# A change to a kernel

A Trainium2 kernel in raw Bass. Each change is traced through the code before it is run; then its result is given, and at the end why.

## The reference

~~~python
import numpy as np
import jax
import jax.numpy as jnp
def _softmax(x, axis=-1):
    return jax.nn.softmax(x, axis=axis)
def _gelu(x):
    return jax.nn.gelu(x, approximate=True)
def _silu(x):
    return jax.nn.silu(x)
def _sigmoid(x):
    return jax.nn.sigmoid(x)
def _layernorm(x, axis=-1, eps=1e-05):
    m = jnp.mean(x, axis=axis, keepdims=True)
    v = jnp.var(x, axis=axis, keepdims=True)
    return (x - m) / jnp.sqrt(v + eps)
def _scatter_add(tgt, idx, src, axis=0):
    return tgt.at[idx].add(src)
def _segment_sum(src, seg, n):
    return jax.ops.segment_sum(src, seg, n)
kernel_name = 'mk_adaln_d1_jaxref_r8_06bfbe'
def setup_inputs(seed: int=0):
    np.random.seed(seed)
    _w = jnp.asarray
    def _L0_attn_setup():
        import jax, jax.numpy as jnp
        import numpy as np
        B, S, HID = (2, 256, 128)
        NH, NKV, D = (16, 4, 64)
        SCALE = 1.0 / np.sqrt(D).astype(np.float32)
        SOFTCAP = 30.0
        WINDOW = 128
        NEG = -1e+30
        key = jax.random.key(seed)
        kx, kq, kk, kv, ko = jax.random.split(key, 5)
        std = 0.02
        return {'x': jax.random.normal(kx, (B, S, HID), jnp.float32), 'Wq': jax.random.normal(kq, (NH * D, HID), jnp.float32) * std, 'Wk': jax.random.normal(kk, (NKV * D, HID), jnp.float32) * std, 'Wv': jax.random.normal(kv, (NKV * D, HID), jnp.float32) * std, 'Wo': jax.random.normal(ko, (HID, NH * D), jnp.float32) * std}
    _L0_attn_in = _L0_attn_setup()
    def _L0_ffn_setup():
        import jax, jax.numpy as jnp
        import numpy as np
        def _moe_forward(x, Wg, W1, b1, W2, b2):
            B, S, H = x.shape
            E = Wg.shape[1]
            tokens = x.reshape(-1, H)
            T = tokens.shape[0]
            C = -(-T // E)
            logits = tokens @ Wg
            gates = jax.nn.softmax(logits, axis=-1)
            idx = jnp.argmax(gates, axis=1)
            mask1 = jax.nn.one_hot(idx, E, dtype=gates.dtype)
            locations1 = jnp.cumsum(mask1, axis=0) - 1.0
            mask1 = mask1 * (locations1 < C).astype(gates.dtype)
            loc_s = jnp.sum(locations1 * mask1, axis=1).astype(jnp.int32)
            gates1 = jnp.sum(gates * mask1, axis=1)
            loc_oh = jax.nn.one_hot(loc_s, C, dtype=gates.dtype)
            dispatch = mask1[:, :, None] * loc_oh[:, None, :]
            combine = gates1[:, None, None] * dispatch
            expert_in = jnp.einsum('tec,th->ech', dispatch, tokens)
            hidden = jax.nn.relu(jnp.einsum('ech,ehf->ecf', expert_in, W1) + b1[:, None, :])
            expert_out = jnp.einsum('ecf,efh->ech', hidden, W2) + b2[:, None, :]
            out = jnp.einsum('tec,ech->th', combine, expert_out)
            return out.reshape(B, S, H)
        key = jax.random.key(seed)
        ks = jax.random.split(key, 6)
        B, S, H, F, E = (4, 256, 128, 512, 8)
        x = jax.random.normal(ks[0], (B, S, H), dtype=jnp.float32)
        Wg = jax.random.normal(ks[1], (H, E), dtype=jnp.float32) * (1.0 / np.sqrt(H))
        W1 = jax.random.normal(ks[2], (E, H, F), dtype=jnp.float32) * (1.0 / np.sqrt(H))
        b1 = jnp.zeros((E, F), dtype=jnp.float32)
        W2 = jax.random.normal(ks[3], (E, F, H), dtype=jnp.float32) * (1.0 / np.sqrt(F))
        b2 = jnp.zeros((E, H), dtype=jnp.float32)
        return {'x': x, 'Wg': Wg, 'W1': W1, 'b1': b1, 'W2': W2, 'b2': b2}
    _L0_ffn_in = _L0_ffn_setup()
    _L0_c = _w((lambda *s: np.random.randn(*s).astype(np.float32) * 0.05)(4, 128))
    _L0_wmod = _w((lambda *s: np.random.randn(*s).astype(np.float32) * 0.05)(128, 6 * 128) * 128 ** (-0.5))
    _d = {'L0_attn_x': _L0_attn_in['x'], 'L0_attn_Wq': _L0_attn_in['Wq'], 'L0_attn_Wk': _L0_attn_in['Wk'], 'L0_attn_Wv': _L0_attn_in['Wv'], 'L0_attn_Wo': _L0_attn_in['Wo'], 'L0_ffn_Wg': _L0_ffn_in['Wg'], 'L0_ffn_W1': _L0_ffn_in['W1'], 'L0_ffn_b1': _L0_ffn_in['b1'], 'L0_ffn_W2': _L0_ffn_in['W2'], 'L0_ffn_b2': _L0_ffn_in['b2'], 'L0_c': _L0_c, 'L0_wmod': _L0_wmod}
    _x0 = _d['L0_attn_x']
    _d['L0_attn_x'] = jax.random.normal(jax.random.fold_in(jax.random.key(seed), 1), (4, 1024, 128), dtype=_x0.dtype)
    del _x0
    return _d
def reference(L0_attn_x, L0_attn_Wq, L0_attn_Wk, L0_attn_Wv, L0_attn_Wo, L0_ffn_Wg, L0_ffn_W1, L0_ffn_b1, L0_ffn_W2, L0_ffn_b2, L0_c, L0_wmod):
    def _L0_attn_ref(x, Wq, Wk, Wv, Wo):
        import jax, jax.numpy as jnp
        import numpy as np
        B, S, HID = (2, 256, 128)
        NH, NKV, D = (16, 4, 64)
        SCALE = 1.0 / np.sqrt(D).astype(np.float32)
        SOFTCAP = 30.0
        WINDOW = 128
        NEG = -1e+30
        b, s, _ = x.shape
        n_rep = NH // NKV
        q = (x @ Wq.T).reshape(b, s, NH, D)
        k = (x @ Wk.T).reshape(b, s, NKV, D)
        v = (x @ Wv.T).reshape(b, s, NKV, D)
        k = jnp.repeat(k, n_rep, axis=2)
        v = jnp.repeat(v, n_rep, axis=2)
        scores = jnp.einsum('bqhd,bkhd->bhqk', q, k) * SCALE
        scores = SOFTCAP * jnp.tanh(scores / SOFTCAP)
        i = jnp.arange(s)[:, None]
        j = jnp.arange(s)[None, :]
        mask = (j <= i) & (j > i - WINDOW)
        scores = jnp.where(mask, scores, NEG)
        p = jax.nn.softmax(scores, axis=-1)
        o = jnp.einsum('bhqk,bkhd->bqhd', p, v).reshape(b, s, NH * D)
        return o @ Wo.T
    def _L0_ffn_ref(x, Wg, W1, b1, W2, b2):
        import jax, jax.numpy as jnp
        import numpy as np
        def _moe_forward(x, Wg, W1, b1, W2, b2):
            B, S, H = x.shape
            E = Wg.shape[1]
            tokens = x.reshape(-1, H)
            T = tokens.shape[0]
            C = -(-T // E)
            logits = tokens @ Wg
            gates = jax.nn.softmax(logits, axis=-1)
            idx = jnp.argmax(gates, axis=1)
            mask1 = jax.nn.one_hot(idx, E, dtype=gates.dtype)
            locations1 = jnp.cumsum(mask1, axis=0) - 1.0
            mask1 = mask1 * (locations1 < C).astype(gates.dtype)
            loc_s = jnp.sum(locations1 * mask1, axis=1).astype(jnp.int32)
            gates1 = jnp.sum(gates * mask1, axis=1)
            loc_oh = jax.nn.one_hot(loc_s, C, dtype=gates.dtype)
            dispatch = mask1[:, :, None] * loc_oh[:, None, :]
            combine = gates1[:, None, None] * dispatch
            expert_in = jnp.einsum('tec,th->ech', dispatch, tokens)
            hidden = jax.nn.relu(jnp.einsum('ech,ehf->ecf', expert_in, W1) + b1[:, None, :])
            expert_out = jnp.einsum('ecf,efh->ech', hidden, W2) + b2[:, None, :]
            out = jnp.einsum('tec,ech->th', combine, expert_out)
            return out.reshape(B, S, H)
        return _moe_forward(x, Wg, W1, b1, W2, b2)
    x = L0_attn_x
    mod = (_silu(L0_c) @ L0_wmod).reshape(L0_c.shape[0], 6, 1, -1)
    sa, ca, ga, sb, cb, gb = (mod[:, 0], mod[:, 1], mod[:, 2], mod[:, 3], mod[:, 4], mod[:, 5])
    ga = (2 * (ga >= 0) - 1) * jnp.maximum(jnp.abs(ga), 0.25)
    gb = (2 * (gb >= 0) - 1) * jnp.maximum(jnp.abs(gb), 0.25)
    h = _layernorm(x, axis=-1) * (1 + ca) + sa
    x = x + ga * _L0_attn_ref(h, L0_attn_Wq, L0_attn_Wk, L0_attn_Wv, L0_attn_Wo)
    h = _layernorm(x, axis=-1) * (1 + cb) + sb
    x = x + gb * _L0_ffn_ref(h, L0_ffn_Wg, L0_ffn_W1, L0_ffn_b1, L0_ffn_W2, L0_ffn_b2)
    return x
_drawn_inputs = setup_inputs
def setup_inputs(seed=0):
    import zlib
    import numpy as np
    out = dict(_drawn_inputs(seed))
    spreads = {'L0_ffn_b1': (0.0, 0.8), 'L0_ffn_b2': (0.0, 0.8)}
    factors = {'L0_attn_Wq': 8.0, 'L0_attn_Wk': 8.0, 'L0_attn_Wv': 8.0, 'L0_attn_Wo': 8.0}
    for name, (base, spread) in spreads.items():
        noise = np.random.default_rng([zlib.crc32(name.encode()), seed]).standard_normal(out[name].shape)
        drawn = base * np.exp(spread * noise) if base else spread * noise
        out[name] = jnp.asarray(drawn.astype(out[name].dtype))
    for name, factor in factors.items():
        out[name] = (out[name] * factor).astype(out[name].dtype)
    return out
~~~

## The kernel

This version passes the check below. Parts that the changes do not touch are left out, as marked.

~~~python
from contextlib import ExitStack
import numpy as np
import concourse.bass as bass
from concourse import mybir
F32 = mybir.dt.float32
F32R = mybir.dt.float32r
BF16 = mybir.dt.bfloat16
I32 = mybir.dt.int32
U32 = mybir.dt.uint32
ALU = mybir.AluOpType
ACT = mybir.ActivationFunctionType
P = 128
BATCHES = 4
SEQ = 1024
HEADS, KV, D = 16, 4, 64
REP = HEADS // KV
SOFTCAP = 30.0
SCORE_SCALE = 1.0 / (D ** 0.5 * SOFTCAP)
EPS = 1e-5
EXPERTS, FF = 8, 512
FC = FF // P
TOKENS = BATCHES * SEQ
TILES = TOKENS // P
BATCH_TILES = SEQ // P
BLOCKS = TILES // 2
BT = 2 * P
CAP = TOKENS // EXPERTS
ST = CAP // P
HALF = P // 2
B = 32
HALVES = (slice(0, HALF), slice(HALF, P))
ROW_H, ROW_G, ROW_X, ROW_ID, ROW = 0, P, 2 * P, 3 * P, 400
NO_TOKEN = 1 << 20
K_RING, Q_RING, V_RING, VD_RING, VM_RING, P_RING, PAY_RING = 3, 2, 6, 4, 4, 4, 4
LAST = TILES - 1
OF_TILES = ("before", "pv", "sums", "y", "h2", "logits", "count")
HOME = {
    ("columns",): 0, ("rows",): 1,
    ("before", 0, 0): 2, ("before", 0, 1): 2, ("before", 1, 0): 2, ("before", 1, 1): 1,
    ("count", 0): 2, ("count", 1): 1,
    ("h2", 0): 4, ("h2", 1): 4,
# ... lines 42 to 51 left out
def is_tile(t):
    return 0 <= t < TILES
def first(t):
    return t % BATCH_TILES == 0
def later_tiles(t):
    return t - (t + BATCH_TILES - 1) // BATCH_TILES
def mixes(t):
    return t // BATCH_TILES + 1 if t % VM_RING == 0 else t // VM_RING + 1
def merges(t, h):
    return 2 * later_tiles(t) + h + 1
def build(nc, x, wq, wk, wv, wo, wg, w1, b1, w2, b2, c, wmod, out):
    sorted_rows = nc.dram_tensor("sorted_rows", [EXPERTS * TOKENS, ROW], F32, kind="Internal").ap()
    mod_dram = nc.dram_tensor("mod_dram", [BATCHES, 3 * P], F32, kind="Internal").ap()
    ctx = ExitStack()
    with ctx:
        def sb(name, shape, dt=F32):
            return ctx.enter_context(nc.sbuf_tensor(name, shape, dt))
        def pb(name, shape):
            return ctx.enter_context(nc.psum_tensor(name, shape, F32))
        def sem(name):
            return ctx.enter_context(nc.semaphore(name))
        def sems(*names):
            return [sem(n) for n in names]
        x_sb = sb("x_sb", [P, TILES, P])
        Q = sb("Q", [P, Q_RING, 2 * REP, BT])
        K = sb("K", [P, K_RING, 2, BT])
        V = sb("V", [P, V_RING, KV * D])
        VD = sb("VD", [P, VD_RING, KV * D])
        VM = sb("VM", [P, VM_RING, KV * D])
        PR = sb("PR", [P, P_RING, 2 * REP * P])
        PM = sb("PM", [P, P_RING, 2 * REP * P])
        O = sb("O", [P, 2, 2, REP * P])
        OH = sb("OH", [P, 2, 2, REP * P], F32R)
        OL = sb("OL", [P, 2, 2, REP * P], F32R)
        YT = sb("YT", [P, BT])
        sumsT = sb("sumsT", [P, REP * P])
        RS = sb("RS", [P, HEADS])
        R = sb("R", [P, REP * P])
# ... lines 90 to 92 left out
        WqH, WqL = sb("WqH", [P, HEADS * D], F32R), sb("WqL", [P, HEADS * D], F32R)
        WkH, WkL = sb("WkH", [P, KV * D], F32R), sb("WkL", [P, KV * D], F32R)
        WvH, WvL = sb("WvH", [P, KV * D], F32R), sb("WvL", [P, KV * D], F32R)
# ... lines 96 to 98 left out
        cT = sb("cT", [P, BATCHES])
# ... lines 100 to 110 left out
        XN = sb("XN", [P, BT])
        XH, XL = sb("XH", [P, 2, BT], F32R), sb("XL", [P, 2, BT], F32R)
# ... lines 113 to 116 left out
        PAY = sb("PAY", [P, PAY_RING, ROW])
# ... lines 118 to 128 left out
        before = sb("before", [P, P])
# ... lines 130 to 133 left out
        neg_half = sb("neg_half", [P, 2])
        iota8i, iota8 = sb("iota8i", [P, EXPERTS], I32), sb("iota8", [P, EXPERTS])
        tok_id = sb("tok_id", [P, TILES], I32)
        empty_row = PAY[:, PAY_RING - 1, :]
        rows = []
        for wide in (rows_at[:, :], x_sb[:, :, :].rearrange("p a b -> p (a b)"),
                     Q[:, :, :, :].rearrange("p a b c -> p (a b c)"), PR[:, :, :].rearrange("p a b -> p (a b)")):
# ... lines 141 to 145 left out
        w1_sb = w_stage[:, :].rearrange("p (e f) -> p e f", e=EXPERTS)
# ... lines 147 to 150 left out
        done_rows = [at[:, :].rearrange("p (s d) -> p s d", s=ST) for at in (sumsT, R)]
        own = pb("own", [P, 2, REP * P])
        turns = pb("turns", [P, 6, 512])
        x_in = [sem(f"x_in{b}") for b in range(BATCHES)]
        wk_in, wv_in, wq_in, c_in, wmod_in, wo_in, w1_in, b2_in, rest_in, mod_in = sems(
            "wk_in", "wv_in", "wq_in", "c_in", "wmod_in", "wo_in", "w1_in", "b2_in", "rest_in", "mod_in")
        mod_out, empty_in, row_rest_in = sems("mod_out", "empty_in", "row_rest_in")
        pay_out = [sem(f"pay_out{n}") for n in range(PAY_RING)]
        x1_out = [sem(f"x1_out{n}") for n in range(PAY_RING)]
# ... lines 160 to 163 left out
        consts, banks_cleared, c_exped, c_plus, c_inverted, silu_done, columns_done, rows_done, mod_kept, sa_kept, ca_kept = sems(
            "consts", "banks_cleared", "c_exped", "c_plus", "c_inverted", "silu_done", "columns_done", "rows_done", "mod_kept", "sa_kept", "ca_kept")
        cb_kept, sign_done, size_done, gate_half, gates_kept, weights_h, weights_l = sems(
            "cb_kept", "sign_done", "size_done", "gate_half", "gates_kept", "weights_h", "weights_l")
# ... lines 168 to 186 left out
        stage_q = w_stage[:, 0:HEADS * D]
        stage_k = w_stage[:, HEADS * D:(HEADS + KV) * D]
        stage_v = w_stage[:, (HEADS + KV) * D:(HEADS + 2 * KV) * D]
        stage_m = w_stage[:, (HEADS + 2 * KV) * D:(HEADS + 2 * KV) * D + 6 * P]
        stage_o = w_stage[:, EXPERTS * FF - HEADS * D:EXPERTS * FF].rearrange("p (i n) -> p i n", n=P)
        QH = HEADS * D // 2
        split = (
            (WkH[:, :], WkL[:, :], stage_k), (WqH[:, :QH], WqL[:, :QH], stage_q[:, :QH]), (WvH[:, :], WvL[:, :], stage_v),
            (WqH[:, QH:], WqL[:, QH:], stage_q[:, QH:]),
            (WoH[:, REP:, :], WoL[:, REP:, :], stage_o[:, REP:, :]), (WoH[:, :REP, :], WoL[:, :REP, :], stage_o[:, :REP, :]))
        SPLIT_K, SPLIT_Q0, SPLIT_V, SPLIT_Q1, SPLIT_O1, SPLIT_O0 = range(6)
        split_in = (wk_in, wq_in, wv_in, wq_in, wo_in, wo_in)
        CONSTS = 14
        turn_banks = [turns[:, n, :] for n in (0, 1)]
        up_banks = [own[:, 0, :], own[:, 1, :], turns[:, 2, :], turns[:, 3, :]]
        down_banks = [turns[:, n, :] for n in (4, 5)]
        bank = {}
        def program_sp(sp):
            x_v = x.rearrange("(b t p) d -> b p t d", t=BATCH_TILES, p=P)
            sorted_v = sorted_rows.rearrange("(e n p) r -> e p n r", e=EXPERTS, p=P)[:, :, 0:ST, :]
            sp.dma_start(x_sb[:, 0:BATCH_TILES, :], x_v[0]).then_inc(x_in[0], 16)
            sp.dma_start(cT[:, :], c).then_inc(c_in, 16)
            sp.dma_start(stage_m, wmod).then_inc(wmod_in, 16)
            sp.dma_start(stage_k, wk).then_inc(wk_in, 16)
            sp.dma_start(stage_v, wv).then_inc(wv_in, 16)
            sp.dma_start(stage_q, wq).then_inc(wq_in, 16)
            for b in range(1, BATCHES):
                sp.dma_start(x_sb[:, b * BATCH_TILES:(b + 1) * BATCH_TILES, :], x_v[b]).then_inc(x_in[b], 16)
            sp.dma_start(stage_o, wo.rearrange("p (i n) -> p i n", n=P)).then_inc(wo_in, 16)
            sp.dma_start(Wg[:, :], wg).then_inc(rest_in, 16)
            sp.dma_start(b1_col[:, :, :], b1).then_inc(rest_in, 16)
            sp.wait_ge(consts, CONSTS)
            for e in range(EXPERTS):
                sp.dma_start(sorted_v[e], empty_row.unsqueeze(1).to_broadcast([P, ST, ROW])).then_inc(empty_in, 16)
            sp.wait_ge(cb_kept, 1)
            sp.wait_ge(gates_kept, 1)
            sp.dma_start(mod_dram, mod3_flat).then_inc(mod_out, 16)
            sp.wait_ge(mod_out, 16)
            sp.dma_start(mod[:, :, :, :].rearrange("p b j n -> p (b j n)"),
                         mod_dram.rearrange("b n -> (b n)").unsqueeze(0).to_broadcast([P, BATCHES * 3 * P])).then_inc(mod_in, 16)
            sp.wait_ge(weights_l, len(split))
            sp.wait_ge(columns_done, 1)
            sp.wait_ge(rows_done, 1)
            sp.dma_start(w1_sb, w1.rearrange("e h f -> h e f")).then_inc(w1_in, 16)
            def mix_v(t):
                if first(t):
                    return
                sp.wait_ge(v_kept, t // 2 + 1)
                if t >= VM_RING:
                    sp.wait_ge(pv_done, t - VM_RING + 1)
                for half, tile in enumerate((t, t - 1)):
                    sp.dma_start(VM[HALVES[half], t % VM_RING, :], V[HALVES[half], tile % V_RING, :]).then_inc(mixed_in[t % VM_RING], 16)
            def store_x(t):
                r = t % PAY_RING
                sp.wait_ge(x1_done, t + 1)
                sp.dma_start(out[t * P:(t + 1) * P, :], PAY[:, r, ROW_X:ROW_X + P]).then_inc(x1_out[r], 16)
            for e in range(-24, TILES - 14, 2):
                if is_tile(e + 23):
# ... lines 245 to 248 left out
                    store_x(e + 15)
                if is_tile(e + 24):
                    mix_v(e + 24)
            sp.wait_ge(pv_done, TILES)
            sp.dma_start(b2_row, b2.unsqueeze(0).to_broadcast([P, EXPERTS, P])).then_inc(b2_in, 16)
            sp.wait_ge(empty_in, 16 * EXPERTS)
            sp.wait_ge(scored, 2 * TILES)
            for r in range(PAY_RING):
                sp.wait_ge(pay_out[r], 16 * (TILES // PAY_RING))
            for e in range(EXPERTS):
                if e == 0:
                    sp.dma_start(rows[e][:, :, 0:P], sorted_v[e][:, :, 0:P]).then_inc(rows_in[e], 16)
                    sp.dma_start(rows[e][:, :, P:ROW], sorted_v[e][:, :, P:ROW]).then_inc(row_rest_in, 16)
                    sp.wait_ge(oh_done, 2 * TILES)
                    sp.wait_ge(ol_done, 2 * TILES)
# ... lines 264 to 269 left out
        def program_pe(pe):
            freed = [None] * 6
            def take(*use):
                n = HOME[use[0], *(use[1] % 2, *use[2:])] if use[0] in OF_TILES else HOME[use[0], *use[2:]]
                if freed[n] is not None:
                    pe.wait_ge(freed[n][0], freed[n][1])
                bank[use] = turns[:, n, :]
                return n, bank[use]
# ... lines 278 to 284 left out
            def three_passes(dst, wh, wl, xh, xl):
                pe.matmul(dst, wh, xh, start=True, stop=False)
                pe.matmul(dst, wh, xl, start=False, stop=False)
                return pe.matmul(dst, wl, xh, start=False, stop=True)
# ... lines 289 to 335 left out
                def q(a, lo, hi):
                    return Q[HALVES[a], k % Q_RING, h * REP:(h + 1) * REP, j * P + lo:j * P + hi]
                def keys(a, tile, lo, hi):
                    at = tile % 2 * P
                    return K[HALVES[a], tile // 2 % K_RING, h, at + lo:at + hi]
# ... lines 341 to 361 left out
                def out_of(c, x, g):
                    return ps[32 * g:32 * g + 32, c, x * 2 * P:(x + 1) * 2 * P].rearrange("p (r n) -> p r n", n=HALF)
                def probabilities(p, rows, g, c):
                    return p[rows, (2 * t + g // 2) % P_RING, g % 2 * REP * P:(g % 2 + 1) * REP * P].rearrange(
                        "p (r n) -> p r n", n=P)[:, :, HALVES[c]]
# ... lines 367 to 415 left out
            def turn_y(t):
                n, ps = take("y", t)
                pe.wait_ge(yT_kept, t // 2 + 1)
                pe.transpose(ps[:, 0:P], YT[:, t % 2 * P:(t % 2 + 1) * P], ident[:, :]).then_inc(y_turned, 1)
                freed[n] = h2_done, t + 1
            def turn_h2(t):
                n, ps = take("h2", t)
                pe.wait_ge(h2_done, t + 1)
                pe.transpose(ps[:, 0:P], PAY[:, t % PAY_RING, ROW_H:ROW_H + P], ident[:, :]).then_inc(h2_turned, 1)
                freed[n] = h2_kept, t + 1
            def score_experts(t):
                n, ps = take("logits", t)
                pe.wait_ge(h2_kept, t + 1)
                pe.matmul(ps[:, 0:EXPERTS], h2T[:, :], Wg[:, :], start=True, stop=True).then_inc(logits_done, 1)
                freed[n] = l_kept, t + 1
# ... lines 431 to 440 left out
            pe.wait_ge(silu_done, 1)
            pe.wait_ge(wmod_in, 16)
            for j in range(3):
                last = pe.matmul(ps[:, 4 * j:4 * j + BATCHES], stage_m[:, j * P:(j + 1) * P], siluT[:, :], start=True, stop=True)
            last.then_inc(columns_done, 1)
            freed[n] = ga_sized, 1
            n, ps = take("rows")
            pe.matmul(ps[0:BATCHES, 0:3 * P], siluT[:, :], stage_m[:, 3 * P:6 * P], start=True, stop=True).then_inc(rows_done, 1)
            freed[n] = mod_kept, 1
            pe.wait_ge(consts, CONSTS)
            for e in range(-20, TILES - 8, 2):
                if is_tile(e + 10):
# ... lines 453 to 536 left out
        def program_act(act):
            def split_high(i):
                act.wait_ge(split_in[i], 16)
                act.activation(split[i][0], split[i][2], ACT.Copy).then_inc(weights_h, 1)
            def normalise1(t):
                k, j = divmod(t, 2)
                act.wait_ge(shift1_done, k + 1)
                if k:
                    act.wait_ge(x_turned, k)
                act.activation(XN[:, j * P:(j + 1) * P], x_sb[:, t, :], ACT.Identity, bias=shift1[:, t:t + 1],
                               scale=rstd1[:, t:t + 1]).then_inc(normed1, 1)
            def high_x(k):
                b = 2 * k // BATCH_TILES
                act.wait_ge(x_turned, k + 1)
                if k == 0:
                    act.wait_ge(ca_kept, 1)
                if k >= 2:
                    act.wait_ge(v_projected, k - 1)
                    act.wait_ge(k_projected, k - 1)
                    for g in range(KV):
                        act.wait_ge(q_projected[g], k - 1)
                act.activation(XH[:, k % 2, :], bank["x", k][:, 0:BT], ACT.Identity, bias=sa_col[:, b:b + 1],
                               scale=ca_col[:, b:b + 1]).then_inc(xh_done, 1)
            def keep_k(k):
                act.wait_ge(k_projected, k + 1)
                if k >= K_RING:
                    act.wait_ge(scored, 2 * (2 * (k - K_RING) + 2) + 2)
                act.activation(K[:, k % K_RING, :, :], bank["k", k].rearrange("p (c n) -> p c n", c=2), ACT.Copy).then_inc(k_kept, 1)
# ... lines 565 to 570 left out
            def keep_q(k, n):
                act.wait_ge(q_projected[n], k + 1)
                if k >= Q_RING:
                    act.wait_ge(scored, 2 * (2 * (k - Q_RING) + 1) + 2)
                act.activation(Q[:, k % Q_RING, 2 * n:2 * n + 2, :], bank["q", k, n].rearrange("p (c n) -> p c n", c=2),
                               ACT.Copy).then_inc(q_kept[n], 1)
            def weigh(t, h):
                u = 2 * t + h
                if first(t):
                    act.wait_ge(scored, 2 * t + h + 1)
                else:
                    act.wait_ge(merged, merges(t, h))
                if t >= 2:
                    act.wait_ge(pv_done, t - 1)
                    act.wait_ge(summed, t - 1)
                    act.wait_ge(masked, u - 3)
                pr = PR[:, u % P_RING, :]
                act.activation(pr, own[:, :, :].rearrange("p a n -> p (a n)"), ACT.Tanh, scale=SCORE_SCALE).then_inc(tanhed, 1)
            def expose(t, h):
                u = 2 * t + h
                pr = PR[:, u % P_RING, :]
                act.wait_ge(tanhed, u + 1)
                act.activation(pr, pr, ACT.Exp, scale=SOFTCAP).then_inc(exped, 1)
            def high_o(t, c):
                act.wait_ge(scaled, 2 * t + c + 1)
                if t >= 2:
                    act.wait_ge(wo_done, t // 2)
                act.activation(OH[:, t % 2, c, :], O[:, t % 2, c, :], ACT.Copy).then_inc(oh_done, 1)
            def keep_y(k):
# ... lines 600 to 605 left out
                b = 2 * k // BATCH_TILES
                act.activation(YT[:, :], bank["wo", k][:, 0:BT], ACT.Copy, scale=ga_col[:, b:b + 1]).then_inc(yT_kept, 1)
            def keep_h2(t):
                act.wait_ge(h2_turned, t + 1)
                if t:
                    act.wait_ge(logits_done, t)
                act.activation(h2T[:, :], bank["h2", t][:, 0:P], ACT.Copy).then_inc(h2_kept, 1)
            def gate_row(t):
                act.wait_ge(gate_done, t + 1)
                if t == 0:
                    act.wait_ge(mod_in, 16)
                    act.wait_ge(empty_in, 16 * EXPERTS)
                if t >= PAY_RING:
                    act.wait_ge(pay_out[t % PAY_RING], 16 * (t // PAY_RING))
                act.activation(PAY[:, t % PAY_RING, ROW_G:ROW_G + P], mod[:, t // BATCH_TILES, 2, :], ACT.Copy,
                               scale=gate[:, t:t + 1]).then_inc(g_done, 1)
            def exp_gate(t):
                act.wait_ge(neg_done, t + 1)
                if t:
                    act.wait_ge(e_done, t)
                act.activation(e8[:, :], logits[:, t, :], ACT.Exp, bias=neg_top[:, t:t + 1],
                               accum_out=e_sum[:, t:t + 1]).then_inc(e_done, 1)
            act.wait_ge(c_in, 16)
            act.activation(c_e[:, :], cT[:, :], ACT.Exp, scale=-1.0).then_inc(c_exped, 1)
            split_high(SPLIT_K)
            split_high(SPLIT_Q0)
            split_high(SPLIT_V)
            split_high(SPLIT_Q1)
            act.wait_ge(rows_done, 1)
            act.activation(mod3_flat, bank["rows",][0:BATCHES, 0:3 * P], ACT.Copy).then_inc(mod_kept, 1)
            for e in range(-18, TILES - 4, 2):
                if is_tile(e + 10):
                    expose(e + 10, 1)
                if is_tile(e + 9):
                    high_o(e + 9, 0)
                if is_tile(e + 6):
                    keep_h2(e + 6)
                if is_tile(e + 14):
                    high_x(e // 2 + 7)
                if is_tile(e + 12):
                    keep_q(e // 2 + 6, 1)
# ... lines 647 to 666 left out
                    exp_gate(e + 6)
                if is_tile(e + 11):
                    expose(e + 11, 1)
                if is_tile(e + 16):
                    normalise1(e + 16)
                if is_tile(e + 17):
                    normalise1(e + 17)
                if is_tile(e + 12):
                    weigh(e + 12, 0)
# ... lines 676 to 693 left out
            def split_w1(e):
                if e >= 2:
                    act.wait_ge(up_done, FC * (e - 1))
                act.activation(w1H[:, e % 2, :], w1_sb[:, e, :], ACT.Copy).then_inc(w1H_kept, 1)
            def high_rows(e):
                act.wait_ge(rows_turned, e + 1)
                if e >= 2:
                    act.wait_ge(up_done, FC * (e - 1))
                act.activation(xTH[:, e % 2, :], turn_banks[e % 2], ACT.Copy).then_inc(xTH_kept, 1)
            def relu(e):
                if e >= 2:
                    act.wait_ge(down_done, 2 * (e - 1))
                for f in range(FC):
                    act.wait_ge(up_done, FC * e + f + 1)
                    act.activation(hidden[e % 2][:, f, :], up_banks[f], ACT.Relu, bias=b1_col[:, e, f:f + 1]).then_inc(relu_done, 1)
            act.wait_ge(w1_in, 16)
            act.wait_ge(rest_in, 32)
            act.wait_ge(masked, 2 * TILES)
            split_w1(0)
# ... lines 713 to 721 left out
        def program_dve(dve):
            def split_low(i):
                dve.wait_ge(weights_h, i + 1)
                dve.tensor_tensor(split[i][1], split[i][2], split[i][0].bitcast(F32), ALU.subtract).then_inc(weights_l, 1)
            def measure1(t):
                dve.wait_ge(x_in[t // BATCH_TILES], 16)
                if t >= 2:
                    dve.wait_ge(mv1_done, t - 1)
                dve.bn_stats(stats1[:, t % 2, :], x_sb[:, t, :]).then_inc(stats1_done, 1)
            def gather1(t):
                dve.wait_ge(stats1_done, t + 1)
                dve.bn_aggr(mv1[:, t, :], stats1[:, t % 2, :]).then_inc(mv1_done, 1)
            def full_x(k):
                b = 2 * k // BATCH_TILES
                x_ps = bank["x", k][:, 0:BT]
                dve.wait_ge(xh_done, k + 1)
                dve.tensor_scalar(x_ps, x_ps, ca_col[:, b:b + 1], sa_col[:, b:b + 1], ALU.mult, ALU.add).then_inc(xf_done, 1)
            def low_x(k):
                dve.wait_ge(xf_done, k + 1)
                dve.tensor_tensor(XL[:, k % 2, :], bank["x", k][:, 0:BT], XH[:, k % 2, :].bitcast(F32), ALU.subtract).then_inc(xl_done, 1)
# ... lines 742 to 748 left out
            def turn_sums(t):
                dve.wait_ge(summed, t + 1)
                if t:
                    dve.wait_ge(inverted, t)
                dve.transpose(sumsT[:, :], bank["sums", t]).then_inc(sums_turned, 1)
# ... lines 754 to 764 left out
            def scale(t, c):
# ... lines 766 to 771 left out
                dve.tensor_tensor(O[:, t % 2, c, :].rearrange("p (x r n) -> p x r n", x=2, n=HALF),
                                  bank["pv", t][:, c, :].rearrange("p (x r n) -> p x r n", x=2, n=HALF), inverse, ALU.mult).then_inc(scaled, 1)
            def add_x(t):
                r = t % PAY_RING
                dve.wait_ge(y_turned, t + 1)
                if t >= PAY_RING:
                    dve.wait_ge(pay_out[r], 16 * (t // PAY_RING))
                    dve.wait_ge(x1_out[r], 16 * (t // PAY_RING))
                elif t == 0:
                    dve.wait_ge(empty_in, 16 * EXPERTS)
                dve.tensor_tensor(PAY[:, r, ROW_X:ROW_X + P], bank["y", t][:, 0:P], x_sb[:, t, :], ALU.add).then_inc(x1_done, 1)
            def measure2(t):
                dve.wait_ge(x1_done, t + 1)
                if t:
                    dve.wait_ge(mv2_done, t)
                dve.bn_stats(stats2[:, :], PAY[:, t % PAY_RING, ROW_X:ROW_X + P]).then_inc(stats2_done, 1)
            def gather2(t):
                dve.wait_ge(stats2_done, t + 1)
                dve.bn_aggr(mv2[:, t, :], stats2[:, :]).then_inc(mv2_done, 1)
            def normalise2(t):
                dve.wait_ge(rstd2_done, t + 1)
                dve.tensor_scalar(bank["y", t][:, P:2 * P], PAY[:, t % PAY_RING, ROW_X:ROW_X + P], mv2[:, t, 0:1], rstd2[:, t:t + 1],
                                  ALU.subtract, ALU.mult).then_inc(n_done, 1)
# ... lines 795 to 800 left out
            def shift2(t):
                dve.wait_ge(m_done, t + 1)
                dve.tensor_tensor(PAY[:, t % PAY_RING, ROW_H:ROW_H + P], bank["y", t][:, P:2 * P], mod[:, t // BATCH_TILES, 0, :],
                                  ALU.add).then_inc(h2_done, 1)
            def keep_logits(t):
                dve.wait_ge(logits_done, t + 1)
                dve.tensor_copy(logits[:, t, :], bank["logits", t][:, 0:EXPERTS]).then_inc(l_kept, 1)
            def top8(t):
                dve.wait_ge(l_kept, t + 1)
                dve.max(top[:, t, :], logits[:, t, :]).then_inc(top_done, 1)
            def which(t):
                dve.wait_ge(top_done, t + 1)
                dve.max_index(top_at[:, t, :], top[:, t, :], logits[:, t, :]).then_inc(at_done, 1)
            def negate(t):
                dve.wait_ge(top_done, t + 1)
                dve.tensor_scalar(neg_top[:, t:t + 1], top[:, t, 0:1], -1.0, None, ALU.mult).then_inc(neg_done, 1)
            def invert_gate(t):
                dve.wait_ge(e_done, t + 1)
                dve.reciprocal(gate[:, t:t + 1], e_sum[:, t:t + 1]).then_inc(gate_done, 1)
# ... lines 820 to 825 left out
            def prepare_silu():
# ... lines 827 to 830 left out
                dve.wait_ge(c_inverted, 1)
                dve.tensor_tensor(siluT[:, :], cT[:, :], c_r[:, :], ALU.mult).then_inc(silu_done, 1)
            def keep_columns():
                col = bank["columns",]
                dve.wait_ge(columns_done, 1)
                dve.tensor_copy(sa_col[:, :], col[:, 0:BATCHES]).then_inc(sa_kept, 1)
                dve.tensor_scalar(ca_col[:, :], col[:, 4:4 + BATCHES], 1.0, None, ALU.add).then_inc(ca_kept, 1)
                dve.tensor_scalar(ga_sign[:, :], col[:, 8:8 + BATCHES], 0.0, 0.5, ALU.is_ge, ALU.subtract).then_inc(ga_signed, 1)
                dve.tensor_copy(ga_col[:, :], col[:, 8:8 + BATCHES]).then_inc(ga_kept, 1)
                dve.wait_ge(ga_kept, 1)
                dve.scalar_tensor_tensor(ga_size[:, :], ga_col[:, :], -1.0, col[:, 8:8 + BATCHES], ALU.mult, ALU.max).then_inc(ga_sized, 1)
                dve.wait_ge(ga_signed, 1)
                dve.wait_ge(ga_sized, 1)
                dve.scalar_tensor_tensor(ga_size[:, :], ga_size[:, :], 0.25, ga_sign[:, :], ALU.max, ALU.mult).then_inc(ga_half, 1)
                dve.wait_ge(ga_half, 1)
                dve.tensor_scalar(ga_col[:, :], ga_size[:, :], 2.0, None, ALU.mult).then_inc(ga_done, 1)
            def prepare_mod():
                gate_b = mod3[:, 2, :]
                dve.wait_ge(mod_kept, 1)
                dve.tensor_scalar(mod3[:, 1, :], mod3[:, 1, :], 1.0, None, ALU.add).then_inc(cb_kept, 1)
                dve.tensor_scalar(sign_b, gate_b, 0.0, 0.5, ALU.is_ge, ALU.subtract).then_inc(sign_done, 1)
                dve.scalar_tensor_tensor(size_b, gate_b, -1.0, gate_b, ALU.mult, ALU.max).then_inc(size_done, 1)
                dve.wait_ge(sign_done, 1)
                dve.wait_ge(size_done, 1)
                dve.scalar_tensor_tensor(size_b, size_b, 0.25, sign_b, ALU.max, ALU.mult).then_inc(gate_half, 1)
                dve.wait_ge(gate_half, 1)
                dve.tensor_scalar(gate_b, size_b, 2.0, None, ALU.mult).then_inc(gates_kept, 1)
            dve.memset(turns[:, 0:4, :], 0.0).then_inc(banks_cleared, 1)
            prepare_silu()
            for e in range(-24, TILES - 6, 2):
# ... lines 861 to 913 left out
                if e == -16:
                    keep_columns()
                    split_low(SPLIT_K)
                    split_low(SPLIT_Q0)
                    split_low(SPLIT_V)
                    split_low(SPLIT_Q1)
                    prepare_mod()
                if is_tile(e + 16):
                    full_x(e // 2 + 8)
                    low_x(e // 2 + 8)
                if is_tile(e + 9):
                    add_x(e + 9)
                if is_tile(e + 7):
                    invert_gate(e + 7)
# ... lines 928 to 948 left out
            def low_w1(e):
                dve.wait_ge(w1H_kept, e + 1)
                dve.tensor_tensor(w1L[:, e % 2, :], w1_sb[:, e, :], w1H[:, e % 2, :].bitcast(F32), ALU.subtract).then_inc(w1L_kept, 1)
            def low_rows(e):
                dve.wait_ge(xTH_kept, e + 1)
                dve.tensor_tensor(xTL[:, e % 2, :], turn_banks[e % 2], xTH[:, e % 2, :].bitcast(F32), ALU.subtract).then_inc(xTL_kept, 1)
# ... lines 955 to 981 left out
        def program_pool(pool):
            pool.memset(zeros[:, :], 0.0).then_inc(consts, 1)
            pool.memset(ones32[:, :], 1.0).then_inc(consts, 1)
            pool.memset(ones_b[:, :], 1.0).then_inc(consts, 1)
            pool.memset(neg_half[:, :], -0.5).then_inc(consts, 1)
            pool.memset(PAY[:, :, :], 0.0).then_inc(consts, 1)
            pool.wait_ge(consts, 1)
            pool.affine_select(out=ident[:, :], in_=zeros[:, :], compare_op=ALU.not_equal, fill=1.0, base=0,
                               pattern=[[-1, P]], channel_multiplier=1).then_inc(consts, 1)
            pool.affine_select(out=before[:, :], in_=zeros[:, :], compare_op=ALU.is_ge, fill=1.0, base=0,
                               pattern=[[1, P]], channel_multiplier=-1).then_inc(consts, 1)
            pool.affine_select(out=earlier, in_=zeros[:, :], compare_op=ALU.is_ge, fill=1.0, base=0,
                               pattern=[[-1, P]], channel_multiplier=1).then_inc(consts, 1)
            pool.wait_ge(consts, 5)
            pool.memset(empty_row[:, ROW_ID:ROW_ID + 1].bitcast(I32), NO_TOKEN).then_inc(consts, 1)
            pool.iota(iota8i[:, :], pattern=[[1, EXPERTS]], base=0, channel_multiplier=0).then_inc(consts, 1)
            pool.iota(tok_id[:, :], pattern=[[P, TILES]], base=0, channel_multiplier=1).then_inc(consts, 1)
            pool.wait_ge(consts, 10)
            pool.tensor_copy(iota8[:, :], iota8i[:, :]).then_inc(consts, 1)
            pool.tensor_scalar(seen[:, 0, :], iota8i[:, :], float(TOKENS // P), None, ALU.mult).then_inc(consts, 1)
            pool.tensor_copy(earlier_b[:, :], earlier).then_inc(consts, 1)
            def rstd1_of(k):
                s = slice(2 * k, 2 * k + 2)
# ... lines 1005 to 1041 left out
            def mark(t):
                pool.wait_ge(at_done, t + 1)
                pool.tensor_scalar(onehot[:, t, :], iota8[:, :], top_at[:, t, 0:1], None, ALU.is_equal).then_inc(one_done, 1)
            def number_slot(t):
                pool.wait_ge(slot_done, t + 1)
                pool.tensor_copy(slot_i[:, t:t + 1], slot[:, t:t + 1]).then_inc(slot_i_done, 1)
# ... lines 1048 to 1052 left out
            def name_row(t):
                r = t % PAY_RING
                if t >= PAY_RING:
                    pool.wait_ge(pay_out[r], 16 * (t // PAY_RING))
                else:
                    pool.wait_ge(empty_in, 16 * EXPERTS)
                pool.tensor_copy(PAY[:, r, ROW_ID:ROW_ID + 1].bitcast(I32), tok_id[:, t:t + 1]).then_inc(id_done, 1)
            def scatter(t):
                r = t % PAY_RING
                pool.wait_ge(id_done, t + 1)
                pool.wait_ge(slot_i_done, t + 1)
                pool.wait_ge(g_done, t + 1)
                pool.indirect_dma_start(sorted_rows, bass.IndirectOffsetOnAxis(ap=slot_i[:, t:t + 1], axis=0), PAY[:, r, :], None,
                                        bounds_check=EXPERTS * TOKENS - 1, oob_is_err=False).then_inc(pay_out[r], 16)
# ... lines 1067 to 1122 left out
def kernel(L0_attn_x, L0_attn_Wq, L0_attn_Wk, L0_attn_Wv, L0_attn_Wo, L0_ffn_Wg, L0_ffn_W1, L0_ffn_b1,
# ... lines 1124 to 1142 left out
    args = [nc.dram_tensor(f"{n}_dram", a.shape, F32, kind="ExternalInput").ap() for n, a in arrays.items()]
    out = nc.dram_tensor("out_dram", (TOKENS, P), F32, kind="ExternalOutput").ap()
# ... lines 1145 to 1148 left out
~~~

## The check

Each version is built for the chip and then run in the instruction-level simulator with its race detector on. The run must end, and the outputs must be finite and agree with the reference within bounds. A version can fail by a data race, a semaphore race, a deadlock, NaN or inf, wrong values, a read of memory that it has not written, or a refusal by the build. The simulator fills memory that was never written with NaN and refuses most reads of bytes that still belong to an earlier tile.

## Change 1, to the kernel above

~~~diff
--- before.py
+++ after.py
@@ -29,13 +29,14 @@
 HALF = P // 2
 B = 32
 HALVES = (slice(0, HALF), slice(HALF, P))
-ROW_H, ROW_G, ROW_X, ROW_ID, ROW = 0, P, 2 * P, 3 * P, 400
+ROW_H, ROW_ID, ROW_G, ROW_X, ROW = 0, P, P + 4, 2 * P + 4, 3 * P + 4
 NO_TOKEN = 1 << 20
+W1_TILE = 8
 K_RING, Q_RING, V_RING, VD_RING, VM_RING, P_RING, PAY_RING = 3, 2, 6, 4, 4, 4, 4
 LAST = TILES - 1
 OF_TILES = ("before", "pv", "sums", "y", "h2", "logits", "count")
 HOME = {
-    ("columns",): 0, ("rows",): 1,
+    ("columns",): 0, ("rows",): 2,
     ("before", 0, 0): 2, ("before", 0, 1): 2, ("before", 1, 0): 2, ("before", 1, 1): 1,
     ("count", 0): 2, ("count", 1): 1,
     ("h2", 0): 4, ("h2", 1): 4,
@@ -134,7 +135,7 @@
         neg_half = sb("neg_half", [P, 2])
         iota8i, iota8 = sb("iota8i", [P, EXPERTS], I32), sb("iota8", [P, EXPERTS])
         tok_id = sb("tok_id", [P, TILES], I32)
-        empty_row = PAY[:, PAY_RING - 1, :]
+        empty_row = sb("empty_row", [P, ROW])
         rows = []
         for wide in (rows_at[:, :], x_sb[:, :, :].rearrange("p a b -> p (a b)"),
                      Q[:, :, :, :].rearrange("p a b c -> p (a b c)"), PR[:, :, :].rearrange("p a b -> p (a b)")):
@@ -151,9 +152,10 @@
         done_rows = [at[:, :].rearrange("p (s d) -> p s d", s=ST) for at in (sumsT, R)]
         own = pb("own", [P, 2, REP * P])
         turns = pb("turns", [P, 6, 512])
+        x_first = sem("x_first")
         x_in = [sem(f"x_in{b}") for b in range(BATCHES)]
-        wk_in, wv_in, wq_in, c_in, wmod_in, wo_in, w1_in, b2_in, rest_in, mod_in = sems(
-            "wk_in", "wv_in", "wq_in", "c_in", "wmod_in", "wo_in", "w1_in", "b2_in", "rest_in", "mod_in")
+        wk_in, wv_in, wq0_in, wq1_in, c_in, wmod_in, wmod2_in, wo_in, w1_in, b2_in, rest_in, mod_in = sems(
+            "wk_in", "wv_in", "wq0_in", "wq1_in", "c_in", "wmod_in", "wmod2_in", "wo_in", "w1_in", "b2_in", "rest_in", "mod_in")
         mod_out, empty_in, row_rest_in = sems("mod_out", "empty_in", "row_rest_in")
         pay_out = [sem(f"pay_out{n}") for n in range(PAY_RING)]
         x1_out = [sem(f"x1_out{n}") for n in range(PAY_RING)]
@@ -191,12 +193,12 @@
         stage_o = w_stage[:, EXPERTS * FF - HEADS * D:EXPERTS * FF].rearrange("p (i n) -> p i n", n=P)
         QH = HEADS * D // 2
         split = (
-            (WkH[:, :], WkL[:, :], stage_k), (WqH[:, :QH], WqL[:, :QH], stage_q[:, :QH]), (WvH[:, :], WvL[:, :], stage_v),
-            (WqH[:, QH:], WqL[:, QH:], stage_q[:, QH:]),
+            (WkH[:, :], WkL[:, :], stage_k), (WqH[:, QH:], WqL[:, QH:], stage_q[:, QH:]),
+            (WqH[:, :QH], WqL[:, :QH], stage_q[:, :QH]), (WvH[:, :], WvL[:, :], stage_v),
             (WoH[:, REP:, :], WoL[:, REP:, :], stage_o[:, REP:, :]), (WoH[:, :REP, :], WoL[:, :REP, :], stage_o[:, :REP, :]))
-        SPLIT_K, SPLIT_Q0, SPLIT_V, SPLIT_Q1, SPLIT_O1, SPLIT_O0 = range(6)
-        split_in = (wk_in, wq_in, wv_in, wq_in, wo_in, wo_in)
-        CONSTS = 14
+        SPLIT_K, SPLIT_Q1, SPLIT_Q0, SPLIT_V, SPLIT_O1, SPLIT_O0 = range(6)
+        split_in = (wk_in, wq1_in, wq0_in, wv_in, wo_in, wo_in)
+        CONSTS = 15
         turn_banks = [turns[:, n, :] for n in (0, 1)]
         up_banks = [own[:, 0, :], own[:, 1, :], turns[:, 2, :], turns[:, 3, :]]
         down_banks = [turns[:, n, :] for n in (4, 5)]
@@ -204,30 +206,32 @@
         def program_sp(sp):
             x_v = x.rearrange("(b t p) d -> b p t d", t=BATCH_TILES, p=P)
             sorted_v = sorted_rows.rearrange("(e n p) r -> e p n r", e=EXPERTS, p=P)[:, :, 0:ST, :]
-            sp.dma_start(x_sb[:, 0:BATCH_TILES, :], x_v[0]).then_inc(x_in[0], 16)
-            sp.dma_start(cT[:, :], c).then_inc(c_in, 16)
-            sp.dma_start(stage_m, wmod).then_inc(wmod_in, 16)
+            sp.dma_start(x_sb[:, 0:2, :], x_v[0][:, 0:2, :]).then_inc(x_first, 16)
             sp.dma_start(stage_k, wk).then_inc(wk_in, 16)
+            sp.dma_start(stage_q[:, QH:], wq[:, QH:]).then_inc(wq1_in, 16)
+            sp.dma_start(stage_q[:, :QH], wq[:, :QH]).then_inc(wq0_in, 16)
             sp.dma_start(stage_v, wv).then_inc(wv_in, 16)
-            sp.dma_start(stage_q, wq).then_inc(wq_in, 16)
+            sp.dma_start(x_sb[:, 2:BATCH_TILES, :], x_v[0][:, 2:BATCH_TILES, :]).then_inc(x_in[0], 16)
+            sp.wait_ge(consts, CONSTS)
+            for e in range(EXPERTS):
+                sp.dma_start(sorted_v[e], empty_row[:, :].unsqueeze(1).to_broadcast([P, ST, ROW])).then_inc(empty_in, 16)
             for b in range(1, BATCHES):
                 sp.dma_start(x_sb[:, b * BATCH_TILES:(b + 1) * BATCH_TILES, :], x_v[b]).then_inc(x_in[b], 16)
             sp.dma_start(stage_o, wo.rearrange("p (i n) -> p i n", n=P)).then_inc(wo_in, 16)
             sp.dma_start(Wg[:, :], wg).then_inc(rest_in, 16)
             sp.dma_start(b1_col[:, :, :], b1).then_inc(rest_in, 16)
-            sp.wait_ge(consts, CONSTS)
-            for e in range(EXPERTS):
-                sp.dma_start(sorted_v[e], empty_row.unsqueeze(1).to_broadcast([P, ST, ROW])).then_inc(empty_in, 16)
             sp.wait_ge(cb_kept, 1)
             sp.wait_ge(gates_kept, 1)
             sp.dma_start(mod_dram, mod3_flat).then_inc(mod_out, 16)
             sp.wait_ge(mod_out, 16)
             sp.dma_start(mod[:, :, :, :].rearrange("p b j n -> p (b j n)"),
                          mod_dram.rearrange("b n -> (b n)").unsqueeze(0).to_broadcast([P, BATCHES * 3 * P])).then_inc(mod_in, 16)
-            sp.wait_ge(weights_l, len(split))
-            sp.wait_ge(columns_done, 1)
-            sp.wait_ge(rows_done, 1)
-            sp.dma_start(w1_sb, w1.rearrange("e h f -> h e f")).then_inc(w1_in, 16)
+            def load_w1(e):
+                if e == 0:
+                    sp.wait_ge(weights_l, len(split))
+                    sp.wait_ge(columns_done, 1)
+                    sp.wait_ge(rows_done, 1)
+                sp.dma_start(w1_sb[:, e, :], w1[e]).then_inc(w1_in, 16)
             def mix_v(t):
                 if first(t):
                     return
@@ -249,6 +253,8 @@
                     store_x(e + 15)
                 if is_tile(e + 24):
                     mix_v(e + 24)
+                if W1_TILE <= e + 14 < W1_TILE + 2 * EXPERTS:
+                    load_w1((e + 14 - W1_TILE) // 2)
             sp.wait_ge(pv_done, TILES)
             sp.dma_start(b2_row, b2.unsqueeze(0).to_broadcast([P, EXPERTS, P])).then_inc(b2_in, 16)
             sp.wait_ge(empty_in, 16 * EXPERTS)
@@ -445,6 +451,7 @@
             last.then_inc(columns_done, 1)
             freed[n] = ga_sized, 1
             n, ps = take("rows")
+            pe.wait_ge(wmod2_in, 16)
             pe.matmul(ps[0:BATCHES, 0:3 * P], siluT[:, :], stage_m[:, 3 * P:6 * P], start=True, stop=True).then_inc(rows_done, 1)
             freed[n] = mod_kept, 1
             pe.wait_ge(consts, CONSTS)
@@ -614,7 +621,6 @@
                 act.wait_ge(gate_done, t + 1)
                 if t == 0:
                     act.wait_ge(mod_in, 16)
-                    act.wait_ge(empty_in, 16 * EXPERTS)
                 if t >= PAY_RING:
                     act.wait_ge(pay_out[t % PAY_RING], 16 * (t // PAY_RING))
                 act.activation(PAY[:, t % PAY_RING, ROW_G:ROW_G + P], mod[:, t // BATCH_TILES, 2, :], ACT.Copy,
@@ -625,12 +631,18 @@
                     act.wait_ge(e_done, t)
                 act.activation(e8[:, :], logits[:, t, :], ACT.Exp, bias=neg_top[:, t:t + 1],
                                accum_out=e_sum[:, t:t + 1]).then_inc(e_done, 1)
+            act.dma_start(cT[:, :], c).then_inc(c_in, 16)
+            act.dma_start(stage_m[:, 0:3 * P], wmod[:, 0:3 * P]).then_inc(wmod_in, 16)
+            act.dma_start(stage_m[:, 3 * P:6 * P], wmod[:, 3 * P:6 * P]).then_inc(wmod2_in, 16)
             act.wait_ge(c_in, 16)
             act.activation(c_e[:, :], cT[:, :], ACT.Exp, scale=-1.0).then_inc(c_exped, 1)
             split_high(SPLIT_K)
+            normalise1(0)
+            normalise1(1)
+            split_high(SPLIT_Q1)
+            high_x(0)
             split_high(SPLIT_Q0)
             split_high(SPLIT_V)
-            split_high(SPLIT_Q1)
             act.wait_ge(rows_done, 1)
             act.activation(mod3_flat, bank["rows",][0:BATCHES, 0:3 * P], ACT.Copy).then_inc(mod_kept, 1)
             for e in range(-18, TILES - 4, 2):
@@ -640,7 +652,7 @@
                     high_o(e + 9, 0)
                 if is_tile(e + 6):
                     keep_h2(e + 6)
-                if is_tile(e + 14):
+                if is_tile(e + 14) and e + 14 > 1:
                     high_x(e // 2 + 7)
                 if is_tile(e + 12):
                     keep_q(e // 2 + 6, 1)
@@ -667,9 +679,9 @@
                     exp_gate(e + 6)
                 if is_tile(e + 11):
                     expose(e + 11, 1)
-                if is_tile(e + 16):
+                if is_tile(e + 16) and e + 16 > 1:
                     normalise1(e + 16)
-                if is_tile(e + 17):
+                if is_tile(e + 17) and e + 17 > 1:
                     normalise1(e + 17)
                 if is_tile(e + 12):
                     weigh(e + 12, 0)
@@ -706,7 +718,7 @@
                 for f in range(FC):
                     act.wait_ge(up_done, FC * e + f + 1)
                     act.activation(hidden[e % 2][:, f, :], up_banks[f], ACT.Relu, bias=b1_col[:, e, f:f + 1]).then_inc(relu_done, 1)
-            act.wait_ge(w1_in, 16)
+            act.wait_ge(w1_in, 16 * EXPERTS)
             act.wait_ge(rest_in, 32)
             act.wait_ge(masked, 2 * TILES)
             split_w1(0)
@@ -724,7 +736,7 @@
                 dve.wait_ge(weights_h, i + 1)
                 dve.tensor_tensor(split[i][1], split[i][2], split[i][0].bitcast(F32), ALU.subtract).then_inc(weights_l, 1)
             def measure1(t):
-                dve.wait_ge(x_in[t // BATCH_TILES], 16)
+                dve.wait_ge(x_first if t < 2 else x_in[t // BATCH_TILES], 16)
                 if t >= 2:
                     dve.wait_ge(mv1_done, t - 1)
                 dve.bn_stats(stats1[:, t % 2, :], x_sb[:, t, :]).then_inc(stats1_done, 1)
@@ -777,8 +789,6 @@
                 if t >= PAY_RING:
                     dve.wait_ge(pay_out[r], 16 * (t // PAY_RING))
                     dve.wait_ge(x1_out[r], 16 * (t // PAY_RING))
-                elif t == 0:
-                    dve.wait_ge(empty_in, 16 * EXPERTS)
                 dve.tensor_tensor(PAY[:, r, ROW_X:ROW_X + P], bank["y", t][:, 0:P], x_sb[:, t, :], ALU.add).then_inc(x1_done, 1)
             def measure2(t):
                 dve.wait_ge(x1_done, t + 1)
@@ -835,6 +845,8 @@
                 dve.wait_ge(columns_done, 1)
                 dve.tensor_copy(sa_col[:, :], col[:, 0:BATCHES]).then_inc(sa_kept, 1)
                 dve.tensor_scalar(ca_col[:, :], col[:, 4:4 + BATCHES], 1.0, None, ALU.add).then_inc(ca_kept, 1)
+            def keep_gate():
+                col = bank["columns",]
                 dve.tensor_scalar(ga_sign[:, :], col[:, 8:8 + BATCHES], 0.0, 0.5, ALU.is_ge, ALU.subtract).then_inc(ga_signed, 1)
                 dve.tensor_copy(ga_col[:, :], col[:, 8:8 + BATCHES]).then_inc(ga_kept, 1)
                 dve.wait_ge(ga_kept, 1)
@@ -914,13 +926,15 @@
                 if e == -16:
                     keep_columns()
                     split_low(SPLIT_K)
-                    split_low(SPLIT_Q0)
-                    split_low(SPLIT_V)
                     split_low(SPLIT_Q1)
-                    prepare_mod()
                 if is_tile(e + 16):
                     full_x(e // 2 + 8)
                     low_x(e // 2 + 8)
+                if e == -16:
+                    split_low(SPLIT_Q0)
+                    split_low(SPLIT_V)
+                    keep_gate()
+                    prepare_mod()
                 if is_tile(e + 9):
                     add_x(e + 9)
                 if is_tile(e + 7):
@@ -984,7 +998,8 @@
             pool.memset(ones32[:, :], 1.0).then_inc(consts, 1)
             pool.memset(ones_b[:, :], 1.0).then_inc(consts, 1)
             pool.memset(neg_half[:, :], -0.5).then_inc(consts, 1)
-            pool.memset(PAY[:, :, :], 0.0).then_inc(consts, 1)
+            pool.memset(PAY[:, :, ROW_ID:ROW_G], 0.0).then_inc(consts, 1)
+            pool.memset(empty_row[:, :], 0.0).then_inc(consts, 1)
             pool.wait_ge(consts, 1)
             pool.affine_select(out=ident[:, :], in_=zeros[:, :], compare_op=ALU.not_equal, fill=1.0, base=0,
                                pattern=[[-1, P]], channel_multiplier=1).then_inc(consts, 1)
@@ -992,11 +1007,11 @@
                                pattern=[[1, P]], channel_multiplier=-1).then_inc(consts, 1)
             pool.affine_select(out=earlier, in_=zeros[:, :], compare_op=ALU.is_ge, fill=1.0, base=0,
                                pattern=[[-1, P]], channel_multiplier=1).then_inc(consts, 1)
-            pool.wait_ge(consts, 5)
+            pool.wait_ge(consts, 6)
             pool.memset(empty_row[:, ROW_ID:ROW_ID + 1].bitcast(I32), NO_TOKEN).then_inc(consts, 1)
             pool.iota(iota8i[:, :], pattern=[[1, EXPERTS]], base=0, channel_multiplier=0).then_inc(consts, 1)
             pool.iota(tok_id[:, :], pattern=[[P, TILES]], base=0, channel_multiplier=1).then_inc(consts, 1)
-            pool.wait_ge(consts, 10)
+            pool.wait_ge(consts, 11)
             pool.tensor_copy(iota8[:, :], iota8i[:, :]).then_inc(consts, 1)
             pool.tensor_scalar(seen[:, 0, :], iota8i[:, :], float(TOKENS // P), None, ALU.mult).then_inc(consts, 1)
             pool.tensor_copy(earlier_b[:, :], earlier).then_inc(consts, 1)
@@ -1054,11 +1069,11 @@
                 r = t % PAY_RING
                 if t >= PAY_RING:
                     pool.wait_ge(pay_out[r], 16 * (t // PAY_RING))
-                else:
-                    pool.wait_ge(empty_in, 16 * EXPERTS)
                 pool.tensor_copy(PAY[:, r, ROW_ID:ROW_ID + 1].bitcast(I32), tok_id[:, t:t + 1]).then_inc(id_done, 1)
             def scatter(t):
                 r = t % PAY_RING
+                if t == 0:
+                    pool.wait_ge(empty_in, 16 * EXPERTS)
                 pool.wait_ge(id_done, t + 1)
                 pool.wait_ge(slot_i_done, t + 1)
                 pool.wait_ge(g_done, t + 1)
~~~

### Trace

1. The hunks in order.
- Row layout: `ROW_H, ROW_ID, ROW_G, ROW_X, ROW` = 0, 128, 132, 260, 388. `W1_TILE = 8`. `("rows",)` moves from bank 1 to bank 2.
- `empty_row` becomes its own [128, 388] tensor.
- Semaphores `x_first`, `wq0_in`, `wq1_in` and `wmod2_in` appear; `wq_in` goes.
- Weight splits are reordered K, Q1, Q0, V, O1, O0. `CONSTS = 15`.
- SP: batch 0 of x is loaded in two pieces, wq in two halves, the fills come earlier, and w1 is loaded per expert inside the loop.
- PE: a `wmod2_in` wait before the rows matmul.
- ACT: three DMAs, early `normalise1(0)`, `normalise1(1)` and `high_x(0)`, loop guards, `w1_in` at 128, and one `empty_in` wait removed.
- DVE: `measure1` wait, `add_x` wait removed, `keep_gate` split off and moved with `prepare_mod` behind `full_x(0)`, `low_x(0)`.
- Pool: smaller PAY memset, `empty_row` memset, counts 6 and 11, `empty_in` wait moved to `scatter`.

2. Row layout. H is 0:128, ID 128:132, G 132:260, X 260:388; no overlap, and the total is 388. Could a scattered row contain unwritten bytes? `shift2` writes H, `gate_row` writes G, `add_x` writes X, `name_row` writes column 128, and `pool.memset(PAY[:, :, ROW_ID:ROW_G], 0.0)` covers 128:132. All 388 are covered. The SP load splits at P and ROW, so `P:388` carries ID, G and X. For a 4096-column wide buffer, two rows of 4*388 = 1552 fit, as two of 1600 did. The carving lines are left out, as is `finish`.

3. Pool counts. Memsets: zeros 1, ones32 2, ones_b 3, neg_half 4, PAY 5, empty_row 6. Selects 7, 8, 9. `wait_ge(consts, 6)` covers the empty_row memset before NO_TOKEN overwrites one word. NO_TOKEN is 10, iota8i 11, tok_id 12. `wait_ge(consts, 11)` covers iota8i before the copy that reads it. Then 13, 14, 15, which equals CONSTS. The later Pool write of PAY's ID column follows the wait at 11, so it is ordered after the PAY memset.

4. Removed `empty_in` waits. They protected PAY's last slot, which was the source of the fills. The source is now `empty_row`, written only before CONSTS is reached, and SP waits `consts, CONSTS` before filling. DRAM still needs fill before scatter: `if t == 0: pool.wait_ge(empty_in, 16 * EXPERTS)` stands in `scatter`, and later scatters issue behind it on Pool. The value 128 is the full count of eight DMAs, so no partial count is trusted. PAY's memset and the X, G and H writes touch disjoint columns.

5. x loads. `x_first` reaches 16 for tiles 0 and 1; `x_in[0]` covers 2 to 7. `measure1(0)` and `(1)` wait on `x_first`, `measure1(2)` on `x_in[0]`, `measure1(8)` on `x_in[1]`. ACT reads tiles 0 and 1 after `shift1_done`, which derives from those statistics; `rstd1_of` is partly left out.

6. wmod. Columns read `stage_m` 0:384 after `wmod_in`; rows read 384:768 after `wmod2_in`. Each is one DMA on its own semaphore with full count 16. The cT wait still precedes the exp.

7. Split order. ACT increments `weights_h` for K, Q1, Q0, V as 1, 2, 3, 4, and DVE's `split_low` runs the same indices. `split_in` follows: wk, wq1, wq0, wv. Each half's load range matches its split entry. PE's waits on `weights_l` are inside left-out parts of the projections; no printed line there contradicts the new numbering.

8. Does the early chain deadlock? ACT: exp, split K, `normalise1(0)`, `(1)`, split Q1, `high_x(0)`. The last needs `x_turned` 1 and `ca_kept`. PE: columns, rows, consts, then `turn_x(0)`. Columns needs `silu_done`, which needs the exp, ahead of everything blocking on ACT. `ca_kept` comes from `keep_columns`, before `full_x(0)` on DVE. `full_x(0)` needs `xh_done` 1; the earlier DVE splits need only `weights_h` 1 and 2, both before `high_x(0)`. So the order holds, provided `turn_x(0)` does not need a bank freed behind these.

9. That bank. Bank 0 frees at `ga_sized`, now behind `full_x(0)`. Bank 2 frees at `mod_kept`, now behind `high_x(0)`. An x transpose homed in 0 or 2 would close a cycle; one in 1 would have done so with the old rows home, and the move clears bank 1. The `("x",)` line of HOME is left out. If the x bank is any of 1, 3, 4 or 5, nothing blocks. After `high_x(0)`, ACT does Q0, V and the rows copy, needing only DMAs and `rows_done`; DVE does Q0, V, `keep_gate`, `prepare_mod`. A later `take` of bank 0 or 2 is therefore released.

10. Bank 2 contents. The DVE memset of `turns[:, 0:4, :]` covers bank 2. `silu_done` comes from a later DVE instruction on the FIFO queue, and PE waits for it before columns and rows. The rows copy reads bank 2 before PE's next `take`, through `freed[n] = mod_kept, 1`. Bank 0's last readers in `keep_gate` end with the instruction that increments `ga_sized`. `full_x` reads the column scales after `xh_done`, hence after `ca_kept`.

11. Guards. `high_x(0)` would fall at e = -14, where `e + 14 > 1` is false; at e = -12, `high_x(1)` runs. `normalise1(0)` and `(1)` at e = -16 are skipped; 2 and 3 run at -14. Each is issued once, so `normed1` and `xh_done` counts stay.

12. w1. `8 <= e + 14 < 24` gives e = -6, -4, ..., 8: indices 0 to 7. Load 0 waits for `weights_l` 6, `columns_done`, `rows_done`, hence every reader of `w_stage`; later loads issue behind that wait. ACT waits 16 * 8 = 128. `w1[e]` is [128, 512], equal to `w1_sb[:, e, :]`. SP previously made these waits before any `mix_v`, so weight splitting did not depend on its loop. SP's consts wait depends only on Pool's opening work.

13. SP's `cb_kept` and `gates_kept` waits precede its loop, and DVE gives them after `full_x(0)`. That chain uses loads already issued by SP or ACT, so no cycle arises. Space: 1552 B for `empty_row`, less 192 B from PAY; the total cannot be formed from the printed lines. Aliases of `earlier`, `sign_b` and `size_b` are also left out.

14. Weighing: no printed line gives a fault. The riskiest spot is the early `high_x(0)` against bank release; moving `("rows",)` to 2 releases bank 1, and `keep_columns` gives `ca_kept` in time. The riskiest new access is the scatter over filled rows, closed by `scatter`'s `empty_in` wait. The forecast is a pass, with the hidden HOME entry as the main reserve.

Verdict before the run: it passes the check (chance of passing: 84 in 100).

### Result

The version passed the check.

## Why change 1 passed

A near version produced NaN or inf:

~~~text
NonfiniteError: sorted_rows has 1280 nan elements, 0.6443298969072164%
~~~

From that version to this one:

~~~diff
--- before.py
+++ after.py
@@ -136,5 +136,5 @@
         iota8i, iota8 = sb("iota8i", [P, EXPERTS], I32), sb("iota8", [P, EXPERTS])
         tok_id = sb("tok_id", [P, TILES], I32)
-        empty_row = sb("empty_row", [P, ROW_G])
+        empty_row = sb("empty_row", [P, ROW])
         rows = []
         for wide in (rows_at[:, :], x_sb[:, :, :].rearrange("p a b -> p (a b)"),
@@ -213,4 +213,7 @@
             sp.dma_start(stage_v, wv).then_inc(wv_in, 16)
             sp.dma_start(x_sb[:, 2:BATCH_TILES, :], x_v[0][:, 2:BATCH_TILES, :]).then_inc(x_in[0], 16)
+            sp.wait_ge(consts, CONSTS)
+            for e in range(EXPERTS):
+                sp.dma_start(sorted_v[e], empty_row[:, :].unsqueeze(1).to_broadcast([P, ST, ROW])).then_inc(empty_in, 16)
             for b in range(1, BATCHES):
                 sp.dma_start(x_sb[:, b * BATCH_TILES:(b + 1) * BATCH_TILES, :], x_v[b]).then_inc(x_in[b], 16)
@@ -218,7 +221,4 @@
             sp.dma_start(Wg[:, :], wg).then_inc(rest_in, 16)
             sp.dma_start(b1_col[:, :, :], b1).then_inc(rest_in, 16)
-            sp.wait_ge(consts, CONSTS)
-            for e in range(EXPERTS):
-                sp.dma_start(sorted_v[e][:, :, 0:ROW_G], empty_row[:, :].unsqueeze(1).to_broadcast([P, ST, ROW_G])).then_inc(empty_in, 16)
             sp.wait_ge(cb_kept, 1)
             sp.wait_ge(gates_kept, 1)
~~~

Among the first 512 rows of each expert in `sorted_rows`, which are the rows that the fills write and the final loads read, every row that no token reaches must still be finite across its full width, because the final loads read whole row ranges such as `sorted_v[e][:, :, P:ROW]`. Here `empty_row` is `[P, ROW]`, its memset covers all 388 columns, and each fill sends `to_broadcast([P, ST, ROW])`. `scatter(0)` waits for `empty_in` at 16 * 8 = 128 before any token row overwrites the fill, and `sp.wait_ge(empty_in, 16 * EXPERTS)` precedes the loads.

The near version filled only `sorted_v[e][:, :, 0:ROW_G]`, 132 of 388 columns. Columns 132 to 387, G and X, stayed unwritten wherever no token row landed. The message fits: 1280 NaN at 0.6443298969072164% means 198656 elements, which is 512 rows of 388, one expert's capacity. 1280 is 5 times 256, and 388 - 132 = 256, so five empty slots. The load was likely a full-width one in the omitted part of the expert loop, since the printed `e == 0` loads are narrower.

The rule comes from the message and the stated check: the simulator fills memory that was never written with NaN. The second difference, issuing the fills before the later x loads, does not explain the NaNs. What stale DRAM would do on a chip: not run.

The trace in hindsight. The forecast was right. Steps 2 and 4 decided it: a scattered row covers 388 columns, and `scatter` waits for 128. They close token rows and ordering, but never test that the fill covers all 388 columns of slots without a token, which is where the near version failed; only step 1 records the [128, 388] shape. Steps 7, 9 and 13 rested partly on left-out lines: the projections' `weights_l` waits, the x home, the aliases and the space total. The pass settles that the early `high_x(0)` closes no cycle, that those waits fit the new split order, and that space suffices in this build.

To carry over. When a change narrows or reshapes the source that pre-fills a DRAM buffer, compare the filled columns with the columns later loaded for slots that no scatter reaches, not only with the scattered rows.
